# A change to a kernel

A Trainium2 kernel in Tile for eight cores. Each change is traced through the code before it is run; then its result is given, and at the end why.

## The inputs

From the reference program:

~~~python
kernel_name = 'mk_seq_postln_d1_jaxref_r8_02c4b4'
_drawn_inputs = setup_float32
def setup_float32(seed: int=0):
    np.random.seed(seed)
    _w = jnp.asarray
    def _L0_attn_setup():
        import jax, jax.numpy as jnp
        import numpy as np
        DIM = 128
        HEADS = 16
        DIM_HEAD = DIM // HEADS
        LATENT = DIM // 4
        SCALE = DIM_HEAD ** (-0.5)
        key = jax.random.key(0)
        ks = jax.random.split(key, 8)
        B, S = (2, 256)
        init = lambda k, shape, fan_in: jax.random.normal(k, shape, jnp.float32) * fan_in ** (-0.5)
        return {'x': jax.random.normal(ks[0], (B, S, DIM), jnp.float32), 'Wq': init(ks[1], (DIM, DIM), DIM), 'bq': jnp.zeros((DIM,), jnp.float32), 'Wl': init(ks[2], (DIM, LATENT), DIM), 'bl': jnp.zeros((LATENT,), jnp.float32), 'Wk': init(ks[3], (LATENT, DIM), LATENT), 'bk': jnp.zeros((DIM,), jnp.float32), 'Wv': init(ks[4], (LATENT, DIM), LATENT), 'bv': jnp.zeros((DIM,), jnp.float32), 'Wo': init(ks[5], (DIM, DIM), DIM), 'bo': jnp.zeros((DIM,), jnp.float32)}
    _L0_attn_in = _L0_attn_setup()
    def _L0_ffn_setup():
        import jax, jax.numpy as jnp
        import numpy as np
        B, L, H, E, FF, C = (4, 256, 128, 8, 512, 2)
        key = jax.random.key(0)
        ks = jax.random.split(key, 6)
        s = 0.02
        return {'x': jax.random.normal(ks[0], (B, L, H), dtype=jnp.float32), 'Wg': jax.random.normal(ks[1], (H, E), dtype=jnp.float32) * s, 'W1': jax.random.normal(ks[2], (E, H, FF), dtype=jnp.float32) * s, 'b1': jnp.zeros((E, FF), dtype=jnp.float32), 'W2': jax.random.normal(ks[3], (E, FF, H), dtype=jnp.float32) * s, 'b2': jnp.zeros((E, H), dtype=jnp.float32)}
    _L0_ffn_in = _L0_ffn_setup()
    _d = {'L0_attn_x': _L0_attn_in['x'], 'L0_attn_Wq': _L0_attn_in['Wq'], 'L0_attn_bq': _L0_attn_in['bq'], 'L0_attn_Wl': _L0_attn_in['Wl'], 'L0_attn_bl': _L0_attn_in['bl'], 'L0_attn_Wk': _L0_attn_in['Wk'], 'L0_attn_bk': _L0_attn_in['bk'], 'L0_attn_Wv': _L0_attn_in['Wv'], 'L0_attn_bv': _L0_attn_in['bv'], 'L0_attn_Wo': _L0_attn_in['Wo'], 'L0_attn_bo': _L0_attn_in['bo'], 'L0_ffn_Wg': _L0_ffn_in['Wg'], 'L0_ffn_W1': _L0_ffn_in['W1'], 'L0_ffn_b1': _L0_ffn_in['b1'], 'L0_ffn_W2': _L0_ffn_in['W2'], 'L0_ffn_b2': _L0_ffn_in['b2']}
    _x0 = _d['L0_attn_x']
    _d['L0_attn_x'] = jax.random.normal(jax.random.fold_in(jax.random.key(0), 1), (16, 256, 128), dtype=_x0.dtype)
    del _x0
    return _d
def setup_float32(seed=0):
    import zlib
    import numpy as np
    out = dict(_drawn_inputs(seed))
    spreads = {'L0_attn_bq': (0.0, 0.436),
     'L0_attn_bl': (0.0, 0.1),
     'L0_attn_bk': (0.0, 0.8),
     'L0_attn_bv': (0.0, 0.1),
     'L0_attn_bo': (0.0, 0.1),
     'L0_ffn_b1': (0.0, 0.427),
     'L0_ffn_b2': (0.0, 0.1)}
    factors = {}
    for name, (base, spread) in spreads.items():
        noise = np.random.default_rng([zlib.crc32(name.encode()), seed]).standard_normal(out[name].shape)
        drawn = base * np.exp(spread * noise) if base else spread * noise
        out[name] = jnp.asarray(drawn.astype(out[name].dtype))
    for name, factor in factors.items():
        out[name] = (out[name] * factor).astype(out[name].dtype)
    return out
def setup_inputs():
    return {k: jnp.asarray(v).astype(jnp.bfloat16) for k, v in setup_float32(0).items()}
~~~

## The kernel

This version passes the check below. Lines that stand in the diff are not repeated here, as marked.

~~~python
import numpy as np
import ml_dtypes
import concourse.bass as bass
from concourse import mybir
BF16 = mybir.dt.bfloat16
FP16 = mybir.dt.float16
F32 = mybir.dt.float32
ALU = mybir.AluOpType
ACTF = mybir.ActivationFunctionType
AX = mybir.AxisListType
ET = mybir.EngineType
DIM = 128
NH = 16
DH = 8
LAT = 32
E = 8
FF = 512
K_SEL = 1024
EPS = 1e-5
SCALE = DH ** -0.5
NCAND = 16
NITER = 6
GROUPS = [list(range(8))]
def input_shard_spec():
    return {"L0_attn_x": (("core_a", "core_b", "hbm"), None, None)}
def _consts():
    p = np.arange(128)
    ident = np.eye(128, dtype=np.float32)
    cbf = ident.astype(ml_dtypes.bfloat16)
    cols = []
# ... lines 31 to 40 stand in the diff
    return cbf, np.ascontiguousarray(cf), c16
def kernel(tc, ins, outs):
    nc = tc.nc
    out = outs[0]
    x_d = ins["L0_attn_x"]
    cbf_np, cf_np, c16_np = _consts()
    cbf_d = nc.inline_tensor(cbf_np, name="k_cbf")
    cf_d = nc.inline_tensor(cf_np, name="k_cf")
# ... lines 49 to 63 stand in the diff
            wl = wp.tile([128, LAT], BF16, name="wl")
            wq = wp.tile([128, 128], BF16, name="wq")
            wk = wp.tile([LAT + 1, 128], BF16, name="wk")
            wv = wp.tile([LAT + 1, 128], BF16, name="wv")
            bl = wp.tile([1, LAT], BF16, name="bl")
            bq = wp.tile([1, 128], BF16, name="bq")
            bo = wp.tile([1, 128], BF16, name="bo")
            wo = wp.tile([128, 128], BF16, name="wo")
            cf = wp.tile([128, NCF], F32, name="cf")
            m16 = wp.tile([128, NCAND], FP16, name="m16")
            wg = wp.tile([128, E], BF16, name="wg")
            wg0 = wp.tile([128, E], BF16, name="wg0")
# ... lines 76 to 86 stand in the diff
            nc.scalar.dma_start(out=cbf[:], in_=cbf_d[:, :])
            nc.sync.dma_start(out=wl[:], in_=ins["L0_attn_Wl"][:, :])
            nc.scalar.dma_start(out=wq[:], in_=ins["L0_attn_Wq"][:, :])
            nc.sync.dma_start(out=wk[0:LAT, :], in_=ins["L0_attn_Wk"][:, :])
            nc.sync.dma_start(out=cf[:], in_=cf_d[:, :])
            nc.scalar.dma_start(out=wv[0:LAT, :], in_=ins["L0_attn_Wv"][:, :])
            xload(nc.sync, 1)
            nc.gpsimd.dma_start(out=bl[:], in_=ins["L0_attn_bl"][:].unsqueeze(0))
            nc.gpsimd.dma_start(out=bq[:], in_=ins["L0_attn_bq"][:].unsqueeze(0))
# ... lines 96 to 165 stand in the diff
                v_ps = smp.tile([128, 2, 128], F32, name="v_ps", tag=tag)
                for i in range(2):
                    t = 2 * b + i
                    nc.tensor.matmul(v_ps[:, i, :], lhsT=latT[:, t * 128:(t + 1) * 128], rhs=wv[:],
                                     start=True, stop=True)
                nc.vector.tensor_copy(vaug[:, 2 * b:2 * b + 2, :, 0:DH],
                                      v_ps[:].rearrange("p t (h d) -> p t h d", h=NH))
            UNITS = [(b, jb, rp, vp) for b in range(2) for jb in range(2) for vp in range(2) for rp in range(2)]
# ... lines 174 to 187 stand in the diff
                nc.scalar.activation(pt[:], s_tiles.pop(g)[:], ACTF.Exp, scale=SCALE)
            def pvmul(g):
                b, jb, rp, vp = UNITS[g]
                blk = 2 * b + jb
                first = g % 8 == 0
                if first:
                    pvs[b] = smp.tile([128, 2, NH, DH + 1], F32, name="pv", tag="B" if b == 0 else "A")
                pv, pt = pvs[b], p_tiles.pop(g)
                for ri in range(2):
                    for vi in range(2):
                        h = 4 * (2 * rp + ri) + 2 * vp + vi
                        for ib in range(2):
                            nc.tensor.matmul(pv[:, ib, h, :], lhsT=pt[:, ri, vi, ib * 128:(ib + 1) * 128],
                                             rhs=vaug[:, blk, h, :], start=first, stop=(jb == 1),
                                             skip_group_check=True)
                            first = False
            ats, ys, mvs, rss = {}, {}, {}, {}
            def att_norm(b):
                pv = pvs.pop(b)
                rec = kp.tile([128, 2, NH], F32, name="rec")
                nc.vector.reciprocal(rec[:], pv[:, :, :, DH])
                at = kp.tile([128, 2, 128], BF16, name="at")
# ... lines 210 to 215 stand in the diff
                    nc.tensor.transpose(aT_ps[:, i, :], ats[b][:, i, :], ident)
# ... lines 217 to 230 stand in the diff
                for i in range(2):
                    nc.vector.bn_stats(st[:, i, :], src[:, i, :])
                for i in range(2):
                    nc.vector.bn_aggr(mv[:, i, :], st[:, i, :])
                ve = kp.tile([128, 2], F32, name="ve")
                nc.vector.tensor_scalar(ve[:], mv[:, :, 1], EPS, None, op0=ALU.add)
# ... lines 237 to 244 stand in the diff
                                            rss[b][:, i:i + 1], op0=ALU.subtract, op1=ALU.mult)
            def att_h(b):
                for i in range(2):
                    nc.vector.tensor_scalar(h_sb[:, 2 * b + i, :], ys[b][:, i, :], mvs[b][:, i, 0:1],
                                            rss[b][:, i:i + 1], op0=ALU.subtract, op1=ALU.mult)
            def ht_T(b, tag):
                hT_ps = smp.tile([128, 2, 128], BF16, name="hT_ps", tag=tag)
                for i in range(2):
                    nc.tensor.transpose(hT_ps[:, i, :], ht[:, 2 * b + i, :], ident)
                nc.vector.tensor_copy(hT[:, 2 * b:2 * b + 2, :], hT_ps[:])
            hTf = hT[:].rearrange("p t k -> p (t k)")
            def logits(b, tag):
                l_ps = smp.tile([128, 256], F32, name="l_ps", tag=tag)
                nc.tensor.matmul(l_ps[:], lhsT=wgr[:].rearrange("p e c -> p (e c)"), rhs=hTf[:, tok(b)],
                                 start=True, stop=True)
                nc.vector.tensor_copy(a2a_in[:, tok(b)], l_ps[:])
            lt = wp.tile([128, 4, E], F32, name="lt")
            def logits_T(b, tag):
                lt_ps = smp.tile([128, 2, E], F32, name="lt_ps", tag=tag)
                for i in range(2):
                    t = 2 * b + i
                    nc.tensor.matmul(lt_ps[:, i, :], lhsT=a2a_in[:, t * 128:(t + 1) * 128],
                                     rhs=identf.rearrange("p (e c) -> p e c", c=NCAND)[:, :, 0],
                                     start=True, stop=True)
                nc.vector.tensor_copy(lt[:, 2 * b:2 * b + 2, :], lt_ps[:])
            wgp = wp.tile([128, E], BF16, name="wgp")
            wgr = wp.tile([128, E, NCAND], BF16, name="wgr")
            w1p = wp.tile([128, E, FF], BF16, name="w1p")
# ... lines 273 to 280 stand in the diff
                nc.vector.tensor_mul(sq[:], wg[:], wg[:])
                nrm_ps = smp.tile([128, E], F32, name="nrm_ps", tag=tag)
                nc.tensor.matmul(nrm_ps[:], lhsT=onesb[:], rhs=sq[:], start=True, stop=True)
# ... lines 284 to 362 stand in the diff
                                 start=True, stop=True)
# ... lines 364 to 504 stand in the diff
~~~

## The check

Each version is built for the chip and then run in the instruction-level simulator with its race detector on. The run must end, and the outputs must be finite and agree with the reference within bounds. A version can fail by a data race, a semaphore race, a deadlock, NaN or inf, wrong values, a read of memory that it has not written, or a refusal by the build. The simulator fills memory that was never written with NaN and refuses most reads of bytes that still belong to an earlier tile. Tile gives a tile its slot at its first write; tiles of one tag take their slots in the order in which the code first writes them, while other ready work may be reordered; a deadlock over slots is found when the kernel is built.

## Change 1, to the kernel above

~~~diff
--- before.py
+++ after.py
@@ -31,10 +31,12 @@
     for v in range(4):
         cols.append(((p % 32) // 8 == v).astype(np.float32))
     c = p % NCAND
+    offs = [2.0 * (c + 1) / 17.0 ** (i + 1) for i in range(NITER)] + [np.zeros(128)]
+    cols.append(offs[0] - 1.0)
     for i in range(NITER):
-        cols.append(2.0 * (c + 1) / 17.0 ** (i + 1))
+        cols.append(offs[i + 1] - offs[i])
     for i in range(NITER):
-        cols.append(np.full(128, 2.0 / 17.0 ** (i + 1)))
+        cols += [np.full(128, 2.0 / 17.0 ** (i + 1))] * NCAND
     cf = np.stack(cols, axis=1).astype(np.float32)
     cf = np.concatenate([cf, ident], axis=1).astype(np.float32)
     c16 = (p[:, None] % NCAND == np.arange(NCAND)[None, :]).astype(np.float16)
@@ -49,15 +51,15 @@
     c16_d = nc.inline_tensor(c16_np, name="k_c16")
     NCF = cf_np.shape[1]
     with tc.sbuf_pool(name="w", bufs=1) as wp, tc.sbuf_pool(name="work", bufs=4) as kp, \
-            tc.psum_pool(name="big", bufs=3) as bigp, tc.psum_pool(name="small", bufs=1) as smp, \
-            tc.manual_schedule(engines={ET.PE, ET.Activation, ET.DVE, ET.Pool, ET.SP}):
+            tc.psum_pool(name="small", bufs=1) as smp, tc.manual_schedule(engines={ET.PE, ET.Activation, ET.DVE, ET.Pool, ET.SP}):
         a2a_in = wp.tile([128, 512], F32, name="a2a_in")
         a2a_out = wp.tile([128, 512], F32, name="a2a_out")
         tau_all = wp.tile([1, 8, 1], F32, name="tau_all")
-        o_mine = wp.tile([128, 4, 128], BF16, name="o_mine")
-        o_all = wp.tile([128, 8, 512], BF16, name="o_all")
-        with tc.collective(replica_groups=GROUPS, shared_outs=[a2a_out[:], tau_all[:], o_all[:]], sems=3) as cc:
-            s_a2a, s_tau, s_out = cc.sems
+        o_mine = [wp.tile([128, 2, 128], BF16, name=f"o_mine{b}") for b in range(2)]
+        o_all = [wp.tile([128, 8, 256], BF16, name=f"o_all{b}") for b in range(2)]
+        with tc.collective(replica_groups=GROUPS, shared_outs=[a2a_out[:], tau_all[:], o_all[0][:], o_all[1][:]],
+                           sems=4) as cc:
+            s_a2a, s_tau, *s_out = cc.sems
             x_sb = wp.tile([128, 4, 128], BF16, name="x_sb")
             cbf = wp.tile([128, 128], BF16, name="cbf")
             ident = cbf[:, 0:128]
@@ -76,11 +78,14 @@
             w1 = wp.tile([128, E, FF], BF16, name="w1")
             w10 = wp.tile([128, E, FF], BF16, name="w10")
             w2 = wp.tile([128, E, 4, 128], BF16, name="w2")
-            b2b = wp.tile([128, E, 128], BF16, name="b2b")
+            b2z = wp.tile([32, 4, 128], BF16, name="b2z")
             dum = wp.tile([1, 8], F32, name="dum")
-            ones_row = wp.tile([1, 256], BF16, name="ones_row")
+            onesb = wp.tile([128, 128], BF16, name="onesb")
+            ones256 = onesb[0:1, :].unsqueeze(1).broadcast_to([1, 2, 128])
+            km = wp.tile([128, 2, 4, 256], BF16, name="km")
+            nc.vector.memset(onesb[:], 1.0)
             nc.vector.memset(dum[:], 0.0)
-            nc.vector.memset(ones_row[:], 1.0)
+            nc.vector.memset(km[:, 0], 0.0)
             def xload(eng, b):
                 eng.dma_start(out=x_sb[:, 2 * b:2 * b + 2, :], in_=x_d[b].rearrange("(p i) d -> p i d", i=2))
             xload(nc.sync, 0)
@@ -96,70 +101,79 @@
             nc.gpsimd.dma_start(out=wk[LAT:LAT + 1, :], in_=ins["L0_attn_bk"][:].unsqueeze(0))
             nc.gpsimd.dma_start(out=wv[LAT:LAT + 1, :], in_=ins["L0_attn_bv"][:].unsqueeze(0))
             vmask = cf[:, 0:4]
-            offc = cf[:, 4:4 + NITER]
-            stepc = cf[:, 4 + NITER:4 + 2 * NITER]
-            identf = cf[:, 4 + 2 * NITER:4 + 2 * NITER + 128]
+            C0 = 4
+            C1 = C0 + 1 + NITER
+            C2 = C1 + NITER * NCAND
+            identf = cf[:, C2:C2 + 128]
             nc.scalar.activation(dum[:], dum[:], ACTF.Exp)
+            ones_f = wp.tile([1, 128], F32, name="ones_f")
+            mhalf = wp.tile([128, 4], F32, name="mhalf")
+            half = wp.tile([128, 1], F32, name="half")
+            latT = wp.tile([LAT + 1, 512], BF16, name="latT")
+            vaug = wp.tile([128, 4, NH, DH + 1], BF16, name="vaug")
+            ht = wp.tile([128, 4, 128], BF16, name="ht")
+            nc.vector.memset(latT[LAT:LAT + 1, :], 1.0)
+            nc.vector.memset(vaug[:, :, :, DH:DH + 1], 1.0)
+            nc.vector.memset(ht[:, :, 0:1], 1.0)
+            nc.gpsimd.memset(mhalf[:], -0.5)
+            nc.gpsimd.memset(half[:], 0.5)
+            nc.gpsimd.memset(km[:, 1], 0.0)
+            nc.gpsimd.memset(ones_f[:], 1.0)
+            nc.gpsimd.memset(b2z[:], 0.0)
+            nc.gpsimd.memset(w10[0:1, :, :], 0.0)
             nc.sync.dma_start(out=wo[:], in_=ins["L0_attn_Wo"][:, :])
             nc.sync.dma_start(out=bo[:], in_=ins["L0_attn_bo"][:].unsqueeze(0))
             nc.sync.dma_start(out=m16[:], in_=c16_d[:, :])
             nc.sync.dma_start(out=wg[:], in_=ins["L0_ffn_Wg"][:, :])
             nc.sync.dma_start(out=wg0[:], in_=ins["L0_ffn_Wg"][0:1, :].broadcast_to([128, E]))
             W1 = ins["L0_ffn_W1"]
+            nc.sync.dma_start(out=w1[0:1, :, :], in_=ins["L0_ffn_b1"][:, :].unsqueeze(0))
             for g in range(2):
                 es = slice(4 * g, 4 * g + 4)
-                nc.sync.dma_start(out=w1[:, es, :], in_=W1[es].rearrange("e h f -> h e f"))
-                nc.sync.dma_start(out=w10[:, es, :],
-                                  in_=W1[es, 0:1, :].rearrange("e h f -> h e f").broadcast_to([128, 4, FF]))
+                nc.sync.dma_start(out=w1[1:128, es, :], in_=W1[es, 1:128, :].rearrange("e h f -> h e f"))
+                nc.sync.dma_start(out=w10[1:128, es, :],
+                                  in_=W1[es, 0:1, :].rearrange("e h f -> h e f").broadcast_to([127, 4, FF]))
             for g in range(2):
                 es = slice(4 * g, 4 * g + 4)
                 nc.sync.dma_start(out=w2[:, es], in_=ins["L0_ffn_W2"][es].rearrange("e (c p) h -> p e c h", p=128))
-            nc.sync.dma_start(out=b2b[:], in_=ins["L0_ffn_b2"][:, :].unsqueeze(0).broadcast_to([128, E, 128]))
-            ones_f = wp.tile([1, 128], F32, name="ones_f")
-            mhalf = wp.tile([128, 4], F32, name="mhalf")
-            half = wp.tile([128, 1], F32, name="half")
-            onesb = wp.tile([128, 128], BF16, name="onesb")
-            latT = wp.tile([LAT + 1, 512], BF16, name="latT")
-            vaug = wp.tile([128, 4, NH, DH + 1], BF16, name="vaug")
-            ht = wp.tile([128, 4, 128], BF16, name="ht")
-            nc.vector.memset(latT[LAT:LAT + 1, :], 1.0)
-            nc.vector.memset(vaug[:], 1.0)
-            nc.vector.memset(ht[:, :, 0:1], 1.0)
-            nc.vector.memset(ones_f[:], 1.0)
-            nc.vector.memset(mhalf[:], -0.5)
-            nc.vector.memset(half[:], 0.5)
-            nc.vector.memset(onesb[:], 1.0)
+            for t in range(4):
+                nc.sync.dma_start(out=b2z[8 * t:8 * t + 8, t, :], in_=ins["L0_ffn_b2"][:, :])
             xT = wp.tile([128, 512], BF16, name="xT")
             qT = wp.tile([128, 512], BF16, name="qT")
-            kT = wp.tile([128, 512], BF16, name="kT")
             qm = wp.tile([128, 2, 4, 256], BF16, name="qm")
             h_sb = wp.tile([128, 4, 128], BF16, name="h_sb")
             hT = wp.tile([128, 4, 128], BF16, name="hT")
             def tok(b):
                 return slice(b * 256, (b + 1) * 256)
+            def warm(n, tag):
+                w_ps = smp.tile([128, 128], F32, name="w_ps", tag=tag)
+                for _ in range(n):
+                    nc.tensor.matmul(w_ps[:], lhsT=onesb[:], rhs=onesb[:], start=True, stop=True)
             def proj_x(b, tag):
                 t_ps = smp.tile([128, 256], BF16, name="t_ps", tag=tag)
                 for i in range(2):
                     nc.tensor.transpose(t_ps[:, i * 128:(i + 1) * 128], x_sb[:, 2 * b + i, :], ident)
                 nc.vector.tensor_copy(xT[:, tok(b)], t_ps[:])
-            def proj_lat(b, tag, eng):
+            def proj_lat(b, tag):
                 lat_ps = smp.tile([LAT, 256], F32, name="lat_ps", tag=tag)
                 nc.tensor.matmul(lat_ps[:], lhsT=wl[:], rhs=xT[:, tok(b)], start=True, stop=False)
-                nc.tensor.matmul(lat_ps[:], lhsT=bl[:], rhs=ones_row[:], start=False, stop=True)
-                if eng is nc.scalar:
-                    nc.scalar.copy(latT[0:LAT, tok(b)], lat_ps[:])
-                else:
-                    nc.vector.tensor_copy(latT[0:LAT, tok(b)], lat_ps[:])
+                nc.tensor.matmul(lat_ps[:], lhsT=bl[:], rhs=ones256, start=False, stop=True)
+                nc.vector.tensor_copy(latT[0:LAT, tok(b)], lat_ps[:])
             def proj_q(b, dst, eng):
                 nc.tensor.matmul(dst, lhsT=wq[:], rhs=xT[:, tok(b)], start=True, stop=False)
-                nc.tensor.matmul(dst, lhsT=bq[:], rhs=ones_row[:], start=False, stop=True)
+                nc.tensor.matmul(dst, lhsT=bq[:], rhs=ones256, start=False, stop=True)
                 if eng is nc.scalar:
                     nc.scalar.copy(qT[:, tok(b)], dst)
                 else:
                     nc.vector.tensor_copy(qT[:, tok(b)], dst)
             def proj_k(b, dst):
                 nc.tensor.matmul(dst, lhsT=wk[:], rhs=latT[:, tok(b)], start=True, stop=True)
-                nc.vector.tensor_copy(kT[:, tok(b)], dst)
+            def rows_k(b, src, r, eng):
+                rows = slice(32 * r, 32 * r + 32)
+                if eng is nc.scalar:
+                    nc.scalar.copy(km[rows, b, r, :], src[rows, :])
+                else:
+                    nc.vector.tensor_copy(km[rows, b, r, :], src[rows, :])
             def mask_q(b, v):
                 nc.vector.tensor_scalar(qm[:, b, v, :], qT[:, tok(b)], vmask[:, v:v + 1], None, op0=ALU.mult)
             def proj_v(b, tag):
@@ -174,14 +188,11 @@
             s_tiles, p_tiles, pvs = {}, {}, {}
             def scores(g):
                 b, jb, rp, vp = UNITS[g]
-                blk = 2 * b + jb
                 s_ps = bigp.tile([128, 2, 2, 256], F32, name="s_ps", tag="bg")
                 s_tiles[g] = s_ps
                 for ri in range(2):
-                    r = 2 * rp + ri
-                    rows = slice(32 * r, 32 * r + 32)
-                    nc.tensor.matmul(s_ps[:, ri], lhsT=kT[rows, blk * 128:(blk + 1) * 128],
-                                     rhs=qm[rows, b, 2 * vp:2 * vp + 2, :], start=True, stop=True)
+                    nc.tensor.matmul(s_ps[:, ri], lhsT=km[:, b, 2 * rp + ri, jb * 128:(jb + 1) * 128],
+                                     rhs=qm[:, b, 2 * vp:2 * vp + 2, :], start=True, stop=True)
             def expo(g):
                 pt = kp.tile([128, 2, 2, 256], BF16, name="pt")
                 p_tiles[g] = pt
@@ -210,6 +221,14 @@
                 nc.vector.tensor_tensor(at[:].rearrange("p i (h d) -> p i h d", h=NH), pv[:, :, :, 0:DH],
                                         rec[:].unsqueeze(3).broadcast_to([128, 2, NH, DH]), op=ALU.mult)
                 ats[b] = at
+            def att_res(b, tag):
+                y_ps = smp.tile([128, 2, 128], F32, name="y_ps", tag=tag)
+                ys[b] = y_ps
+                for i in range(2):
+                    nc.tensor.matmul(y_ps[:, i, :], lhsT=ident, rhs=x_sb[:, 2 * b + i, :], start=(i == 0), stop=False,
+                                     skip_group_check=True)
+                    nc.tensor.matmul(y_ps[:, i, :], lhsT=onesb[0:1, :], rhs=bo[:], start=False, stop=False,
+                                     skip_group_check=True)
             def att_T(b, tag):
                 aT_ps = smp.tile([128, 2, 128], BF16, name="aT_ps", tag=tag)
                 for i in range(2):
@@ -217,14 +236,11 @@
                 aT = kp.tile([128, 2, 128], BF16, name="aT")
                 nc.vector.tensor_copy(aT[:], aT_ps[:])
                 ats[b] = aT
-            def att_out(b, tag):
-                y_ps = smp.tile([128, 2, 128], F32, name="y_ps", tag=tag)
-                ys[b] = y_ps
+            def att_out(b):
                 aT = ats.pop(b)
                 for i in range(2):
-                    nc.tensor.matmul(y_ps[:, i, :], lhsT=ident, rhs=x_sb[:, 2 * b + i, :], start=True, stop=False)
-                    nc.tensor.matmul(y_ps[:, i, :], lhsT=ones_row[:, 0:128], rhs=bo[:], start=False, stop=False)
-                    nc.tensor.matmul(y_ps[:, i, :], lhsT=aT[:, i, :], rhs=wo[:], start=False, stop=True)
+                    nc.tensor.matmul(ys[b][:, i, :], lhsT=aT[:, i, :], rhs=wo[:], start=False, stop=True,
+                                     skip_group_check=True)
             def ln_stats(src, key):
                 st = kp.tile([128, 2, 6], F32, name="st")
                 mv = kp.tile([128, 2, 2], F32, name="mv")
@@ -237,8 +253,6 @@
                 rs = kp.tile([128, 2], F32, name="rs")
                 nc.gpsimd.tensor_tensor(rs[:], ve[:], mhalf[:, 0:2], op=ALU.pow)
                 mvs[key], rss[key] = mv, rs
-            def att_ln(b):
-                ln_stats(ys[b], b)
             def att_ht(b):
                 for i in range(2):
                     nc.vector.tensor_scalar(ht[:, 2 * b + i, 1:128], ys[b][:, i, 1:128], mvs[b][:, i, 0:1],
@@ -273,8 +287,8 @@
             sq = wp.tile([128, E], BF16, name="sq")
             bnd2 = wp.tile([128, 1], F32, name="bnd2")
             bnd = wp.tile([128, 1], F32, name="bnd")
-            off = wp.tile([128, NITER], F32, name="off")
-            step = wp.tile([128, NITER], F32, name="step")
+            off = wp.tile([128, 1 + NITER], F32, name="off")
+            stp = wp.tile([128, NITER, NCAND + 1], F32, name="stp")
             def prep_gate(tag):
                 nc.vector.tensor_sub(wgp[:], wg[:], wg0[:])
                 nc.vector.tensor_copy(wgr[:], wgp[:].unsqueeze(2).broadcast_to([128, E, NCAND]))
@@ -284,79 +298,80 @@
                 nc.vector.tensor_reduce(bnd2[:], nrm_ps[:], axis=AX.X, op=ALU.max)
                 nc.vector.tensor_scalar(bnd2[:], bnd2[:], 128.0 * 1.05, 1e-12, op0=ALU.mult, op1=ALU.add)
                 nc.gpsimd.tensor_tensor(bnd[:], bnd2[:], half[:], op=ALU.pow)
-                nc.vector.tensor_scalar(off[:], offc, bnd[:], None, op0=ALU.mult)
-                nc.vector.tensor_scalar(step[:], stepc, bnd[:], None, op0=ALU.mult)
+            def prep_steps():
+                nc.vector.tensor_scalar(off[:], cf[:, C0:C1], bnd[:], None, op0=ALU.mult)
+                nc.vector.tensor_scalar(stp[:, :, 0:NCAND], cf[:, C1:C2].rearrange("p (i c) -> p i c", c=NCAND),
+                                        bnd[:], None, op0=ALU.mult)
             def prep_w1(e):
                 nc.vector.tensor_sub(w1p[:, e, :], w1[:, e, :], w10[:, e, :])
             FU = [(b, e) for b in range(2) for e in range(E)]
-            u_tiles, h_tiles = {}, {}
+            u_tiles, h_tiles, y2s = {}, {}, {}
             ysb = wp.tile([128, E, 4, 128], BF16, name="ysb")
-            def ffn1(f):
+            def ffn1(f, half_):
                 b, e = FU[f]
-                u_ps = bigp.tile([128, 4, 256], F32, name="u_ps", tag="bg")
-                u_tiles[f] = u_ps
-                for c in range(4):
-                    nc.tensor.matmul(u_ps[:, c, :], lhsT=w1p[:, e, c * 128:(c + 1) * 128], rhs=hTf[:, tok(b)],
+                if half_ == 0:
+                    u_tiles[f] = fp.tile([128, 4, 256], F32, name="u_ps", tag="u")
+                for c in (2 * half_, 2 * half_ + 1):
+                    nc.tensor.matmul(u_tiles[f][:, c, :], lhsT=w1p[:, e, c * 128:(c + 1) * 128], rhs=hTf[:, tok(b)],
                                      start=True, stop=True)
             def gelu(f):
                 hid = kp.tile([128, 4, 256], BF16, name="hid")
                 h_tiles[f] = hid
                 nc.scalar.activation(hid[:], u_tiles.pop(f)[:], ACTF.Gelu)
-            y2s = {}
-            def ffn2(f, tag):
+            def ffn2(f, i):
                 b, e = FU[f]
-                hid = h_tiles.pop(f)
-                y2 = smp.tile([128, 2, 128], F32, name="y2", tag=tag)
-                y2s[f] = y2
-                for i in range(2):
-                    for c in range(4):
-                        nc.tensor.matmul(y2[:, i, :], lhsT=hid[:, c, i * 128:(i + 1) * 128], rhs=w2[:, e, c, :],
-                                         start=(c == 0), stop=(c == 3))
+                if i == 0:
+                    y2s[f] = fp.tile([128, 2, 128], F32, name="y2", tag="y2")
+                hid = h_tiles[f]
+                for c in range(4):
+                    nc.tensor.matmul(y2s[f][:, i, :], lhsT=hid[:, c, i * 128:(i + 1) * 128], rhs=w2[:, e, c, :],
+                                     start=(c == 0), stop=(c == 3))
             def ffn_ev(f):
                 b, e = FU[f]
-                nc.vector.tensor_tensor(ysb[:, e, 2 * b:2 * b + 2, :], y2s.pop(f)[:],
-                                        b2b[:, e, :].unsqueeze(1).broadcast_to([128, 2, 128]), op=ALU.add)
+                y2 = y2s.pop(f)
+                if f in GATED:
+                    for i in range(2):
+                        nc.vector.tensor_scalar(ysb[:, e, 2 * b + i, :], y2[:, i, :], gb[:, 2 * b + i, e:e + 1], None,
+                                                op0=ALU.mult)
+                elif f % 4 == 3:
+                    nc.scalar.copy(ysb[:, e, 2 * b:2 * b + 2, :], y2[:])
+                else:
+                    nc.vector.tensor_copy(ysb[:, e, 2 * b:2 * b + 2, :], y2[:])
             cmp = wp.tile([128, 512], FP16, name="cmp")
             srch = {}
             def search_init():
-                lo = kp.tile([128, 1], F32, name="lo")
-                nc.vector.tensor_scalar(lo[:], bnd[:], -1.0, None, op0=ALU.mult)
-                cand = kp.tile([128, 1], F32, name="cand")
-                nc.vector.tensor_add(cand[:], lo[:], off[:, 0:1])
-                srch["lo"], srch["cand"] = lo, cand
+                n_ps = smp.tile([128, NCAND + 1], F32, name="n_ps", tag="B")
+                nc.vector.memset(n_ps[:, NCAND:NCAND + 1], 1e9)
+                srch["n"] = n_ps
+                srch["cand"] = off[:, 0:1]
             def search_count(it):
                 cnt = kp.tile([128, 1], FP16, name="cnt")
                 with nc.allow_low_precision(reason="counts up to 512 are exact in fp16"):
-                    nc.vector.tensor_scalar(cmp[:], a2a_out[:], srch["cand"][:], 0.0, op0=ALU.is_ge, op1=ALU.add,
+                    nc.vector.tensor_scalar(cmp[:], a2a_out[:], srch["cand"], 0.0, op0=ALU.is_ge, op1=ALU.add,
                                             accum_out=cnt[:])
-                n_ps = smp.tile([128, NCAND], F32, name="n_ps", tag="A")
-                nc.tensor.matmul(n_ps[:], lhsT=cnt[:].broadcast_to([128, 128]), rhs=m16[:], start=True, stop=True)
-                srch["n"] = n_ps
-                if it + 1 < NITER:
-                    base = kp.tile([128, 1], F32, name="base")
-                    nc.vector.tensor_add(base[:], srch["lo"][:], off[:, it + 1:it + 2])
-                    srch["base"] = base
+                srch["cnt"] = cnt
+                nc.vector.tensor_add(stp[:, it, NCAND:NCAND + 1], srch["cand"], off[:, it + 1:it + 2])
+            def search_sum(it):
+                nc.tensor.matmul(srch["n"][:, 0:NCAND], lhsT=srch["cnt"][:].broadcast_to([128, 128]), rhs=m16[:],
+                                 start=True, stop=True)
             def search_update(it):
-                ge = kp.tile([128, NCAND], F32, name="ge")
-                nn = kp.tile([128, 1], F32, name="nn")
-                nc.vector.tensor_scalar(ge[:], srch["n"][:], float(K_SEL) - 0.5, 0.0, op0=ALU.is_ge, op1=ALU.add,
-                                        accum_out=nn[:])
-                if it + 1 < NITER:
-                    cand = kp.tile([128, 1], F32, name="cand")
-                    nc.vector.scalar_tensor_tensor(cand[:], nn[:], step[:, it:it + 1], srch["base"][:],
-                                                   op0=ALU.mult, op1=ALU.add)
-                    srch["cand"] = cand
-                nlo = kp.tile([128, 1], F32, name="lo")
-                nc.vector.scalar_tensor_tensor(nlo[:], nn[:], step[:, it:it + 1], srch["lo"][:],
-                                               op0=ALU.mult, op1=ALU.add)
-                srch["lo"] = nlo
+                ge = kp.tile([128, NCAND + 1], F32, name="ge")
+                cand = kp.tile([128, 1], F32, name="cand")
+                nc.vector.scalar_tensor_tensor(ge[:], srch["n"][:], float(K_SEL) - 0.5, stp[:, it, :],
+                                               op0=ALU.is_ge, op1=ALU.mult, accum_out=cand[:])
+                srch["cand"] = cand[:]
             def search_send():
-                inc = cc.remote_dma_broadcast_einops(tau_all[:], srch["lo"][0:1, :], remote_sem=s_tau,
+                inc = cc.remote_dma_broadcast_einops(tau_all[:], srch["cand"][0:1, :], remote_sem=s_tau,
                                                      repeat="R p f -> S p R f")
                 cc.wait_inc(s_tau, inc, acquire=[tau_all[:]])
             sg = wp.tile([128, 4, E], F32, name="sg")
             gb = wp.tile([128, 4, E], F32, name="gb")
+            gbh = wp.tile([128, 4, E], BF16, name="gbh")
+            gT = wp.tile([32, 128], BF16, name="gT")
             zs = {}
+            def gate_sig():
+                nc.scalar.activation(sg[:], lt[:], ACTF.Tanh, scale=0.5)
+                nc.vector.tensor_scalar(sg[:], sg[:], 0.5, 0.5, op0=ALU.mult, op1=ALU.add)
             def gates():
                 tb_ps = smp.tile([128, E], F32, name="tb_ps", tag="A")
                 nc.tensor.matmul(tb_ps[:], lhsT=ones_f[:], rhs=tau_all[:].rearrange("p r f -> p (r f)"),
@@ -364,141 +379,192 @@
                 gm = wp.tile([128, 4, E], F32, name="gm")
                 nc.vector.tensor_tensor(gm[:], lt[:], tb_ps[:].unsqueeze(1).broadcast_to([128, 4, E]), op=ALU.is_ge)
                 nc.vector.tensor_tensor(gb[:], gm[:], sg[:], op=ALU.mult)
-            def gate_sig():
-                nc.scalar.activation(sg[:], lt[:], ACTF.Tanh, scale=0.5)
-                nc.vector.tensor_scalar(sg[:], sg[:], 0.5, 0.5, op0=ALU.mult, op1=ALU.add)
+                nc.vector.tensor_copy(gbh[:], gb[:])
+            def gates_T():
+                gT_ps = smp.tile([32, 128], BF16, name="gT_ps", tag="A")
+                nc.tensor.transpose(gT_ps[:], gbh[:].rearrange("p t e -> p (t e)"), ident)
+                nc.vector.tensor_copy(gT[:], gT_ps[:])
             dgs = {}
-            def diag(b, eng):
-                for i in range(2):
-                    t = 2 * b + i
-                    dg = kp.tile([128, E, 128], BF16, name="dg")
-                    dgs[t] = dg
-                    for e in range(E):
-                        if e < 6:
-                            nc.vector.tensor_scalar(dg[:, e, :], ident, gb[:, t, e:e + 1], None, op0=ALU.mult)
-                        else:
-                            nc.scalar.activation(dg[:, e, :], ident, ACTF.Copy, scale=gb[:, t, e:e + 1])
-            def combine(b, tag):
+            def diag(t, e, eng):
+                dg = dgp.tile([128, 128], BF16, name="dg", tag=f"dg{t}_{e}")
+                dgs[t, e] = dg
+                if eng == "v":
+                    nc.vector.tensor_scalar(dg[:], ident, gb[:, t, e:e + 1], None, op0=ALU.mult)
+                elif eng == "p":
+                    nc.gpsimd.tensor_scalar(dg[:], ident, gb[:, t, e:e + 1], 1.0, op0=ALU.mult, op1=ALU.mult)
+                else:
+                    nc.scalar.activation(dg[:], ident, ACTF.Copy, scale=gb[:, t, e:e + 1])
+            def comb_start(b, tag):
                 z_ps = smp.tile([128, 2, 128], F32, name="z_ps", tag=tag)
                 zs[b] = z_ps
                 for i in range(2):
                     t = 2 * b + i
-                    nc.tensor.matmul(z_ps[:, i, :], lhsT=ident, rhs=h_sb[:, t, :], start=True, stop=False)
-                    for e in range(E):
-                        nc.tensor.matmul(z_ps[:, i, :], lhsT=dgs[t][:, e, :], rhs=ysb[:, e, t, :], start=False,
-                                         stop=(e == E - 1))
+                    nc.tensor.matmul(z_ps[:, i, :], lhsT=ident, rhs=h_sb[:, t, :], start=(i == 0), stop=False,
+                                     skip_group_check=True)
+                    nc.tensor.matmul(z_ps[:, i, :], lhsT=gT[:], rhs=b2z[:, t, :], start=False, stop=False,
+                                     skip_group_check=True)
+            def comb(b, i, e, last):
+                t = 2 * b + i
+                lhsT = ident if 8 * b + e in GATED else dgs[t, e][:]
+                nc.tensor.matmul(zs[b][:, i, :], lhsT=lhsT, rhs=ysb[:, e, t, :], start=False, stop=last,
+                                 skip_group_check=True)
             def final(b):
                 z = zs[b]
                 ln_stats(z, 2 + b)
                 for i in range(2):
-                    nc.vector.tensor_scalar(o_mine[:, 2 * b + i, :], z[:, i, :], mvs[2 + b][:, i, 0:1],
+                    nc.vector.tensor_scalar(o_mine[b][:, i, :], z[:, i, :], mvs[2 + b][:, i, 0:1],
                                             rss[2 + b][:, i:i + 1], op0=ALU.subtract, op1=ALU.mult)
-            proj_x(0, "A")
-            qk0 = bigp.tile([128, 2, 512], F32, name="qk0", tag="bg")
-            proj_lat(0, "B", nc.vector)
-            proj_q(0, qk0[:, 0, 0:256], nc.scalar)
-            proj_k(0, qk0[:, 1, 0:256])
-            mask_q(0, 0)
-            mask_q(0, 1)
-            scores(0)
-            scores(1)
-            mask_q(0, 2)
-            mask_q(0, 3)
-            proj_v(0, "A")
-            def prep1(g):
-                if g == 0:
-                    proj_x(1, "A")
-                elif g == 1:
-                    proj_lat(1, "A", nc.vector)
-                elif g == 2:
-                    qk1 = smp.tile([128, 2, 256], F32, name="qk1", tag="A")
-                    proj_q(1, qk1[:, 0, :], nc.vector)
-                    proj_k(1, qk1[:, 1, :])
-                elif g == 3:
-                    for v in range(4):
-                        mask_q(1, v)
-                    proj_v(1, "A")
-                elif g == 4:
-                    prep_gate("A")
-                elif g == 8:
-                    att_norm(0)
-                    for e in range(2):
-                        prep_w1(e)
-                elif g == 9:
-                    att_T(0, "B")
-                elif g == 10:
-                    att_out(0, "B")
-                    att_ln(0)
-                    prep_w1(2)
-                    prep_w1(3)
-                    att_ht(0)
-                    att_h(0)
-                elif g == 13:
-                    ht_T(0, "B")
-                elif g == 14:
-                    logits(0, "B")
-                    for e in range(4, E):
-                        prep_w1(e)
-                elif g == 15:
-                    logits_T(0, "B")
-            for g in range(16):
-                expo(g)
-                if g + 2 < 16:
-                    scores(g + 2)
-                if g < 15:
+                inc = cc.remote_dma_broadcast_einops(o_all[b][:], o_mine[b][:].rearrange("p t h -> p (t h)"),
+                                                     remote_sem=s_out[b], repeat="R p f -> S p R f")
+                cc.wait_inc(s_out[b], inc, acquire=[o_all[b][:]])
+            with tc.psum_pool(name="big", bufs=3) as bigp:
+                warm(18, "B")
+                proj_x(0, "A")
+                q0 = bigp.tile([128, 256], F32, name="q0", tag="bg")
+                k0 = bigp.tile([128, 256], F32, name="k0", tag="bg")
+                warm(4, "B")
+                proj_lat(0, "A")
+                proj_q(0, q0[:], nc.scalar)
+                warm(3, "B")
+                proj_k(0, k0[:])
+                mask_q(0, 0)
+                mask_q(0, 1)
+                rows_k(0, k0, 0, nc.vector)
+                rows_k(0, k0, 1, nc.scalar)
+                warm(4, "B")
+                scores(0)
+                rows_k(0, k0, 2, nc.vector)
+                rows_k(0, k0, 3, nc.vector)
+                proj_v(0, "A")
+                scores(1)
+                mask_q(0, 2)
+                mask_q(0, 3)
+                def side(g):
+                    if g == 0:
+                        proj_x(1, "A")
+                    elif g == 1:
+                        proj_lat(1, "A")
+                    elif g == 2:
+                        q1 = smp.tile([128, 256], F32, name="q1", tag="A")
+                        proj_q(1, q1[:], nc.vector)
+                        for v in range(4):
+                            mask_q(1, v)
+                    elif g == 3:
+                        k1 = smp.tile([128, 256], F32, name="k1", tag="A")
+                        proj_k(1, k1[:])
+                        for r in range(4):
+                            rows_k(1, k1, r, nc.vector)
+                    elif g == 4:
+                        proj_v(1, "A")
+                    elif g == 5:
+                        prep_gate("A")
+                    elif g == 6:
+                        prep_steps()
+                        for e in range(2):
+                            prep_w1(e)
+                    elif g == 7:
+                        att_norm(0)
+                    elif g == 8:
+                        att_T(0, "B")
+                        prep_w1(2)
+                    elif g == 9:
+                        att_res(0, "B")
+                        att_out(0)
+                        ln_stats(ys[0], 0)
+                        prep_w1(3)
+                        att_ht(0)
+                        att_h(0)
+                        for e in range(4, 6):
+                            prep_w1(e)
+                    elif g == 12:
+                        ht_T(0, "B")
+                    elif g == 13:
+                        logits(0, "B")
+                        for e in range(6, 8):
+                            prep_w1(e)
+                    elif g == 14:
+                        logits_T(0, "B")
+                for g in range(16):
+                    expo(g)
+                    if g + 2 < 16:
+                        scores(g + 2)
                     pvmul(g)
-                prep1(g)
-                if g == 3:
-                    pass
-            nc.gpsimd.dma_start(out=w1p[0:1, :, :], in_=ins["L0_ffn_b1"][:, :].unsqueeze(0))
-            ffn1(0)
-            pvmul(15)
-            att_norm(1)
-            nc.scalar.activation(dum[:], dum[:], ACTF.Gelu)
-            ffn1(1)
-            att_T(1, "A")
-            def tail1(f):
-                if f == 0:
-                    att_out(1, "A")
-                    att_ln(1)
-                    att_ht(1)
-                elif f == 2:
-                    ht_T(1, "B")
-                    logits(1, "B")
-                    att_h(1)
+                    side(g)
+            with tc.psum_pool(name="ffn", bufs=2, reuse_waits="tile") as fp, tc.sbuf_pool(name="dgp", bufs=1) as dgp:
+                nc.scalar.activation(dum[:], dum[:], ACTF.Gelu)
+                GATED = {14, 15}
+                ev = []
+                def at(t, fn, *a):
+                    ev.append((t, len(ev), fn, a))
+                T0, TF = 2.2, 1.06
+                at(0, att_res, 1, "B")
+                at(0, att_norm, 1)
+                at(0.1, ffn1, 0, 0)
+                at(0.35, ffn1, 0, 1)
+                at(0.6, ffn1, 1, 0)
+                at(0.85, ffn1, 1, 1)
+                at(1.0, att_T, 1, "A")
+                at(1.6, att_out, 1)
+                at(2.0, ln_stats, ys, 1)
+                at(3.4, att_ht, 1)
+                at(4.1, ht_T, 1, "A")
+                at(4.6, att_h, 1)
+                at(4.55, logits, 1, "A")
+                def send_logits():
                     inc = cc.remote_dma_broadcast_einops(a2a_out[:], a2a_in[:], remote_sem=s_a2a,
                                                          rearrange="R (S c) f -> S (R c) f")
                     cc.wait_inc(s_a2a, inc, acquire=[a2a_out[:]])
-                elif f == 3:
-                    logits_T(1, "A")
-                    search_init()
-                elif f == 4:
-                    gate_sig()
-            for f in range(16):
-                gelu(f)
-                if f + 2 < 16:
-                    ffn1(f + 2)
-                tail1(f)
-                if 5 <= f < 5 + NITER:
-                    search_count(f - 5)
-                ffn2(f, "B")
-                ffn_ev(f)
-                if 5 <= f < 5 + NITER:
-                    search_update(f - 5)
-                if f == 4 + NITER:
-                    search_send()
-                if f == 14:
-                    gates()
-                    diag(0, None)
-                    combine(0, "A")
-            final(0)
-            diag(1, None)
-            combine(1, "B")
-            final(1)
-            inc = cc.remote_dma_broadcast_einops(o_all[:], o_mine[:].rearrange("p t h -> p (t h)"), remote_sem=s_out,
-                                                 repeat="R p f -> S p R f")
-            cc.wait_inc(s_out, inc, acquire=[o_all[:]])
-        ov = out[:, :, :].rearrange("(r b) (p i) d -> p r b (i d)", r=8, b=2, i=2)
-        oa = o_all[:].rearrange("p r (b f) -> p r b f", b=2)
-        for r in range(4):
-            (nc.sync if r % 2 == 0 else nc.scalar).dma_start(out=ov[:, 2 * r:2 * r + 2], in_=oa[:, 2 * r:2 * r + 2])
+                at(5.2, send_logits)
+                at(5.5, logits_T, 1, "A")
+                at(5.3, search_init)
+                at(7.5, gate_sig)
+                TS, TI = 6.8, 1.5
+                for it in range(NITER):
+                    at(TS + TI * it, search_count, it)
+                    at(TS + TI * it + .72, search_sum, it)
+                    at(TS + TI * it + 1.15, search_update, it)
+                TE = TS + TI * NITER
+                at(TE, search_send)
+                TG = TE + 1.4
+                at(TG, gates)
+                at(TG + .5, gates_T)
+                for f in range(16):
+                    base = T0 + TF * f
+                    at(base - 1.0, gelu, f)
+                    if f + 2 < 16:
+                        at(base, ffn1, f + 2, 0)
+                        at(base + .26, ffn1, f + 2, 1)
+                    at(base + .53, ffn2, f, 0)
+                    at(base + .79, ffn2, f, 1)
+                    at(base + 1.25, ffn_ev, f)
+                def diags(b, n):
+                    k = 0
+                    for e in range(E):
+                        if 8 * b + e in GATED:
+                            continue
+                        for i in range(2):
+                            diag(2 * b + i, e, "vvpv"[k % 4] if b == 0 else "vvav"[k % 4])
+                            k += 1
+                def combine(b):
+                    for e in range(E):
+                        for i in range(2):
+                            comb(b, i, e, e == E - 1)
+                at(TG + .6, diags, 0, 0)
+                at(TG + 1.0, comb_start, 0, "A")
+                at(TG + 1.5, combine, 0)
+                TZ = T0 + TF * 16 + .5
+                at(max(TG + 2.6, TZ - 1.5), diags, 1, 0)
+                at(max(TG + 3, TZ), final, 0)
+                at(max(TG + 3.1, TZ), comb_start, 1, "B")
+                at(max(TG + 3.5, TZ + .1), combine, 1)
+                at(max(TG + 4.5, TZ + 1), final, 1)
+                ev.sort(key=lambda q: (q[0], q[1]))
+                for _, _, fn, a in ev:
+                    if fn is ln_stats:
+                        a = (a[0][a[1]], a[1])
+                    fn(*a)
+        ov = out[:, :, :].rearrange("(r b) (p i) d -> b p r (i d)", r=8, b=2, i=2)
+        for b in range(2):
+            for r in range(2):
+                (nc.sync if r % 2 == 0 else nc.scalar).dma_start(out=ov[b][:, 4 * r:4 * r + 4],
+                                                                 in_=o_all[b][:, 4 * r:4 * r + 4])
~~~

### Trace

**Step 1, the hunks in order.**
- `_consts`: one new offset column, six offset differences, six steps repeated 16 times each.
- Pools: `bigp` leaves the outer `with`; `o_mine` and `o_all` become two tiles each; `sems=4`.
- Tiles: `b2b` becomes `b2z`, `ones_row` becomes `ones256` (a view of `onesb`), and `km` is new.
- Setup: column indices C0, C1, C2; memsets moved, some to gpsimd; b1 loaded into row 0 of `w1`, with row 0 of `w10` zeroed.
- Projections: `warm`, `rows_k`; `kT` is gone; `scores` contracts over 128 rows.
- Attention output: split into `att_res` and `att_out`; `att_ln` is gone.
- Search: `off` has 7 columns, `stp` is [128,6,17], `n_ps` is kept in tag B.
- Gates: `gbh`, `gT`, a `dg` tile per (t, e), `comb_start`, `comb`, `GATED`.
- Schedule: `side(g)`, a time-sorted event list, two output broadcasts, new `ov`.

**Step 2, constants.** The columns are 4 masks, `offs[0]-1`, 6 differences and 6*16 steps. C0=4, C1=4+1+6=11, C2=11+96=107, and `identf = cf[:, 107:235]` meets the concatenated identity. `offs` has 7 entries, the last zeros, so `offs[i + 1]` with i=5 is in range. `off` is [128,7], which matches `cf[:, C0:C1]`. The indices agree.

**Step 3, does the search still compute the same threshold?** `cand` starts as bnd*(offs0-1), which is lo+off0. At it=0, `stp[:, 0, 16] = cand + off[:, 1]` gives lo+offs1. The update sums (n>=1023.5)*step over 16 columns plus the 17th, where 1e9 passes and contributes that base. So cand = lo + nn*step0 + offs1. At it=5, offs6 is 0, so cand is the final lo, which `search_send` sends. The rounding stays near 1e-7 of the bound. The values hold.

**Step 4, does column 16 of `n_ps` survive six matmuls with start=True?** `nc.vector.memset(n_ps[:, NCAND:NCAND + 1], 1e9)` is written once. The matmul writes columns 0:16. The Trainium skill's PSUM page says that `first_mm` clears the bits over the bank, not the data, and bytes that the matmul does not write stay readable by VectorE. Column 16 is therefore still 1e9. The `scalar_tensor_tensor` has one PSUM tensor and one SBUF tensor, which is legal. Its accumulator must add; the skill does not state the reduction of this form, so a small doubt stays.

**Step 5, PSUM space.** First phase: s_ps is 4 KiB, 2 banks, times 3 is 6, plus A and B makes 8. Second phase: `u` 2 banks times 2 is 4, `y2` 1 times 2 is 2, plus 2 makes 8. Both fit exactly. `q0` and `k0` share tag "bg"; s0 takes the third slot, s1 the slot of q0 (freed by the scalar copy), s2 that of k0, whose `rows_k` copies are emitted before `scores(2)`.

**Step 6, tags A and B in order: can a slot wait on something later?** B: w_ps, pv0 (g=0 to `att_norm(0)` at g=7), aT (8), y (9, read by `att_h(0)` there), hT (12), l (13), lt (14). Then y1 at event 0, last read by `att_h` at 4.6; n_ps at 5.3, last read at 6.8+7.5+1.15=15.45; z1 at 20.3. A: the projections, nrm at g=5, pv1 from g=8, read by `att_norm(1)` at 0; aT 1.0; hT 4.1; l 4.55; lt 5.5; tb 17.2; gT 17.7; z0 18.2, read by `final(0)` at 20.2. Every last reader is emitted before the next first writer. No cycle appears.

**Step 7, the FFN ring.** f=0: gelu at 1.2, ffn1(2) at 2.2, ffn2 at 2.73 and 2.99, ev at 3.45. `u` for f=2 reuses the slot of f=0 after its gelu. `y2` for f=2 begins at 4.85, after 3.45. f=8: its ffn1 is at 8.56, after `ht_T(1)` at 4.1. f=14: ev at 18.29; f=15: ev at 19.35, both after `gates` at 17.2, so `gb` exists for GATED. `combine(1)` at 20.7 follows both. The order holds at both ends.

**Step 8, scores through `km`.** `km[:, 0]` is zeroed on vector and `km[:, 1]` on gpsimd; `rows_k` fills rows 32r..32r+31 of plane r. The other rows are zero, so the 128-row product equals the old 32-row one. `scores(0)` needs planes 0 and 1, written before it; `scores(1)` needs 2 and 3, also written before it. `scores(8)` is emitted at g=6, after the k rows at g=3. `qm` is wholly written per v. Vector and scalar both read k0, in different quadrants.

**Step 9, accumulation with one start per bank.** In `att_res`, i=0 starts and clears the bank; i=1 with start=False finds clear bits and overwrites, and later matmuls add. `comb_start` has the same form. No other start=True falls in that tile while it is open. The sums are right.

**Step 10, biases.** Row 0 of `w1p` is b1-0, and `ht` column 0 is 1.0. Rows 1:128 come from `W1[es, 1:128]` and from 127 broadcast copies. For b2, `gT` row t*8+e meets `b2z[8t+e, t]`, and the other rows are zero from the gpsimd memset, which Tile orders before the DMAs. GATED units scale `ysb` by `gb` and use `ident`, with b2 added through `gT`. The total is gate*(y+b2), as before.

**Step 11, is `rhs=ones256` legal?** It is [1,2,128] against a 2-D output of 256 columns. Partition 0 matches `bl` and `bq`, and the counts agree. Whether the builder compares ranks is not shown. This stays the chief build doubt, beside the keyword `reuse_waits="tile"`.

**Step 12, new reads and the collective.** `vaug` columns 0:DH are written by `proj_v` for all four blocks. `dgs` covers every pair outside GATED; 28 tiles of 256 B are small. `s_a2a, s_tau, *s_out` unpacks 4, one semaphore per transfer, so no wait can be met by another's increments. `o_mine[0]` is a separate tile from `o_mine[1]`, so the early send does not meet the later writes. `ov[b]` is [p, r, 256], matching `o_all[b]`. Names used inside closures (`bigp`, `fp`, `dgp`, `gb`, `GATED`) are bound before they are called.

**Step 13, weighing.** No certain fault was found. The riskiest new access is the lasting read of column 16 of `n_ps`, closed by the memset and by matmuls that write only `srch["n"][:, 0:NCAND]`. What remains is a refusal by the builder over the shape of `ones256` or the accumulator form. The forecast is a pass.

Verdict before the run: it passes the check (chance of passing: 79 in 100).

### Result

The version passed the check.

## Why change 1 passed

A near version deadlocked:

~~~text
concourse.bass_interp.DeadlockException: Deadlock detected!
Tile pv_428 (needed by I-429, InstMatmult from kernel.py::211) is waiting for a slot of tag 'A' of pool 'small' (bufs=1); all of that tag's slots are held by y_ps_414.
If the tiles on a line above must be live at the same time, raise bufs= for their tag or give some of them another tag.
Core 0, ins I-430, InstMatmult from kernel.py::211 deadlocked waiting for instruction I-429, InstMatmult from kernel.py::211 to start in instruction I-430
Core 0, ins I-431, InstMatmult from kernel.py::211 deadlocked waiting for instruction I-429, InstMatmult from kernel.py::211 to start in instruction I-431
[cut]
~~~

From that version to this one:

~~~diff
--- before.py
+++ after.py
@@ -464,5 +464,4 @@
                             prep_w1(e)
                     elif g == 7:
-                        att_res(0, "A")
                         att_norm(0)
                     elif g == 8:
@@ -470,4 +469,5 @@
                         prep_w1(2)
                     elif g == 9:
+                        att_res(0, "B")
                         att_out(0)
                         ln_stats(ys[0], 0)
~~~

The near version broke on slot order in pool `small`, where `bufs=1` gives tags A and B one slot each. A residual tile `y_ps` written early holds its slot until `att_h(0)`, its last reader.

In this version `att_res(0, "B")` stands at g == 9, next to `att_out(0)`, `ln_stats` and `att_h(0)`. Tag B then runs pv for batch 0, released by `att_norm(0)` at g == 7, aT at g == 8, y at g == 9, and hT from g == 12. Tag A is left free for the second pv, first written by `pvmul` at g = 8 under `tag="B" if b == 0 else "A"`.

The near version issued `att_res(0, "A")` at g == 7. Its message says that `pv_428` waits for tag 'A', held by `y_ps_414`. That y could be released only after `att_out(0)` and the later reads at g == 9. `att_out(0)` stands behind `pvmul(8)` on the tensor engine's queue, and the vector engine's reads at g == 9 need its result; the message shows matmuls I-430 and I-431 stuck behind I-429. The deciding rule, one slot per tag handed on only after the holding tile's last use, with the tensor engine's order fixed by `manual_schedule`, fits the message and the stated slot rule.

On a chip. No chip run of this version is shown, and a pass in the simulator leaves that open.

The trace in hindsight. The forecast was right. Step 6 decided it: it lists aT (8), y (9) in tag B and pv1 in tag A from g=8, with each last reader before the next first writer. It did not single out y against pv1 as the tight spot, and step 13 named column 16 of `n_ps` as riskiest instead.

Step 7's "f=8: its ffn1 is at 8.56" is right: that ffn1 is issued from the loop at f=6, at 2.2+1.06*6 = 8.56, and f=8 is the first b=1 unit. 

Steps 4 and 11 rested partly on builder behaviour not shown; the pass settles for the checker the accumulating form, the `ones256` shape and `reuse_waits="tile"`.

To carry over. When a change splits an accumulation so that its first matmul is issued earlier, list the one-slot tag's tiles in first-write order and check that the early tile's last reader is issued before the next tile's first write.
